# A change to a kernel

A Trainium2 kernel in raw Bass. Each change is traced through the code before it is run; then its result is given, and at the end why.

## The inputs

From the reference program:

~~~python
kernel_name = 'mk_decoder_postln_d1_seqx_r4_838ca9'
~~~

The reference program's inputs, by name, type and shape:

~~~text
x: float32 [2, 512, 1024]
ctx_4096: float32 [2, 1024, 1024]
L0_attn_in_proj_w: float32 [1024, 4096]
L0_attn_conv_w: float32 [2048, 4]
L0_attn_conv_b: float32 [2048]
L0_attn_x_proj_w: float32 [96, 2048]
L0_attn_dt_proj_w: float32 [2048, 64]
L0_attn_dt_bias: float32 [2048]
L0_attn_A_log: float32 [2048, 16]
L0_attn_D_param: float32 [2048]
L0_attn_out_proj_w: float32 [1024, 2048]
L0_attn_dt_ln_w: float32 [64]
L0_attn_B_ln_w: float32 [16]
L0_attn_C_ln_w: float32 [16]
L0_xattn_Wq: float32 [1536, 1024]
L0_xattn_Wk: float32 [384, 1024]
L0_xattn_Wv: float32 [384, 1024]
L0_xattn_Wo: float32 [1024, 1536]
L0_ffn_w1: float32 [3584, 1024]
L0_ffn_w1_scale: float32 [28, 8]
L0_ffn_w3: float32 [3584, 1024]
L0_ffn_w3_scale: float32 [28, 8]
L0_ffn_w2: float32 [1024, 3584]
L0_ffn_w2_scale: float32 [8, 28]
~~~

## The kernel

This version passes the check below. Parts that the changes do not touch are left out, as marked.

~~~python
from collections import namedtuple
from collections import namedtuple
from contextlib import ExitStack
import numpy as np
import concourse.bass as bass
from concourse import mybir
F32 = mybir.dt.float32
F32R = mybir.dt.float32r
ALU = mybir.AluOpType
ACT = mybir.ActivationFunctionType
AX_X = mybir.AxisListType.X
P = 128
B, L, H = 2, 512, 1024
TOK = B * L
HT = H // P
# ... lines 16 to 31 left out
class Phase:
# ... lines 33 to 36 left out
    def sem(self, name):
        self.sems.append(self.nc.alloc_semaphore(name))
# ... lines 39 to 50 left out
class Arena:
    def __init__(self, nc, phase, at=BASE):
        self.nc, self.phase, self.at = nc, phase, at
    def __call__(self, name, shape, dt=F32):
        size = 4
        for n in shape[1:]:
            size *= n
        size = (size + 31) // 32 * 32
        assert self.at + size <= TOP, (self.phase, name, self.at + size - TOP)
        t = self.nc.alloc_sbuf_tensor_at(f"{self.phase}_{name}", list(shape), dt, offset=self.at)
        self.at += size
        return t
    def align(self):
        self.at += (BASE - self.at) % LINE
        return self
def f32(ap):
    return ap.bitcast(F32)
def three_passes(nc, out, w_hi, w_lo, x_hi, x_lo, start, stop):
    nc.tensor.matmul(out, w_hi, x_hi, start=start, stop=False)
    nc.tensor.matmul(out, w_hi, x_lo, start=False, stop=False)
    return nc.tensor.matmul(out, w_lo, x_hi, start=False, stop=stop)
Projection = namedtuple("Projection", "sync scalar vector gpsimd tensor r_done dt_done")
Scan = namedtuple("Scan", "sync scalar vector gpsimd tensor load_parameters load_rows load_dt load_u load_xs product early")
class OutputSteps:
    AHEAD, ROUNDED = 2, 1
    def __init__(self, nc, res, d):
        def sem(n):
            return res.sem("step_" + n)
        self.nc, self.d = nc, d
        last = Arena(nc, "step", TOP - 4 * B * IT * L + 4 * 4 * 2 * L)
        self.a_hi, self.a_lo = ([last(f"{n}{s}", [P, L], F32R) for s in range(2)] for n in ("a_hi", "a_lo"))
        self.a, self.gate = ([last(f"{n}{s}", [P, L]) for s in range(2)] for n in ("a", "gate"))
        w0, w_hi0, w_lo0 = last("w0", [P, H]), last("w_hi0", [P, H], F32R), last("w_lo0", [P, H], F32R)
        self.w = [w0, last("w1", [P, H])]
        assert last.at <= TOP - 4 * B * IT * L + 4 * 4 * 2 * L + 4 * HT * TOK
        self.rest = last
        low = Arena(nc, "step", TOP - 4 * B * IT * L)
        self.wraw = [low("wraw0", [P, HT, KV * HD])]
        self.w_hi = [w_hi0, low("w_hi1", [P, H], F32R)]
        assert low.at <= TOP - 4 * B * IT * L + 4 * 4 * 2 * L
        self.wraw.append(last("wraw1", [P, HT, KV * HD]))
        self.w_lo = [w_lo0, last("w_lo1", [P, H], F32R)]
        self.a_ld = [sem(f"a_ld{s}") for s in range(2)]
        self.w_ld = [sem(f"w_ld{s}") for s in range(2)]
        self.silu_done, self.gated = sem("silu_done"), sem("gated")
        self.hi_done, self.lo_done, self.used = sem("hi_done"), sem("lo_done"), sem("used")
    def load(self, sp, n):
        s = n % 2
        if n >= 2:
            sp.wait_ge(self.lo_done, 2 * (n - 2) + 2)
        sp.dma_start(self.a[s][:], self.d["y"][IT + n]).then_inc(self.a_ld[s], 16)
        sp.dma_start(self.gate[s][:], self.d["z"][IT + n]).then_inc(self.a_ld[s], 16)
        sp.dma_start(self.w[s][:], self.d["w_out"][n]).then_inc(self.w_ld[s], 16)
    def silu(self, act, n):
        s = n % 2
        act.wait_ge(self.a_ld[s], 32 * (n // 2 + 1))
        self.nc.scalar.activation(self.gate[s][:], self.gate[s][:], ACT.Silu).then_inc(self.silu_done, 1)
    def product(self, pool, n):
        s = n % 2
        pool.wait_ge(self.silu_done, n + 1)
        self.nc.gpsimd.tensor_tensor(self.a[s][:], self.a[s][:], self.gate[s][:], ALU.mult).then_inc(self.gated, 1)
    def round(self, act, n):
        s = n % 2
        if n >= 2:
            act.wait_ge(self.used, n - 1)
        act.wait_ge(self.w_ld[s], 16 * (n // 2 + 1))
        self.nc.scalar.activation(self.w_hi[s][:], self.w[s][:], ACT.Copy).then_inc(self.hi_done, 1)
        act.wait_ge(self.gated, n + 1)
        self.nc.scalar.activation(self.a_hi[s][:], self.a[s][:], ACT.Copy).then_inc(self.hi_done, 1)
    def remainders(self, dve, n):
        s = n % 2
        dve.wait_ge(self.hi_done, 2 * n + 1)
        self.nc.vector.tensor_tensor(self.w_lo[s][:], self.w[s][:], f32(self.w_hi[s][:]), ALU.subtract).then_inc(self.lo_done, 1)
        dve.wait_ge(self.hi_done, 2 * n + 2)
        self.nc.vector.tensor_tensor(self.a_lo[s][:], self.a[s][:], f32(self.a_hi[s][:]), ALU.subtract).then_inc(self.lo_done, 1)
class FirstLoads:
    FROM, KT, KH = 112 * 1024, NH * HD // P, NH * HD // P // 2
    HEAD = B * NH - 6
    def __init__(self, nc, res):
        at = Arena(nc, "first", BASE + self.FROM)
        self.wo = at("wo", [P, self.KH, P])
        at = Arena(nc, "first", BASE + self.FROM + 4 * 2 * TOK)
        self.a = at("a", [P, self.KT, L])
        assert at.at <= BASE + self.FROM + 4 * HT * TOK
        at = Arena(nc, "first", BASE + self.FROM - 4 * self.KH * P)
        self.wo_next = at("wo_next", [P, self.KH, P])
        self.a_ld, self.wo_ld = res.sem("first_a_ld"), res.sem("first_wo_ld")
    def load(self, sp, d, attn):
        sp.dma_start(self.wo[:], d["w_o"][0]).then_inc(self.wo_ld, 16)
        sp.dma_start(self.wo_next[:], d["w_o"][1]).then_inc(self.wo_ld, 16)
        sp.dma_start(self.a[:], attn[:, :, 0].rearrange("i p l -> p i l")).then_inc(self.a_ld, 16)
def mamba_in(nc, res, d, ps_all, scan):
    sb = Arena(nc, "in")
# ... lines 144 to 149 stand in the diff
    x_hi = sb("x_hi", [P, HT, TOK], F32R)
# ... lines 151 to 158 stand in the diff
    xpw = sb("xpw", [P, IT, E])
    xpw_hi = [sb(f"xpw_hi{s}", [P, E], F32R) for s in range(2)]
    xpw_lo = [sb(f"xpw_lo{s}", [P, E], F32R) for s in range(2)]
    cw = sb("cw", [P, IT, KC])
    cb = sb("cb", [P, IT])
    lnw = sb("lnw", [E, 1])
    eps = sb("eps", [E, 1])
    meanw = sb("meanw", [E, E])
    zero = sb("zero", [P, P], F32R)
    xc_hi = [sb(f"xc_hi{s}", [P, B, L], F32R) for s in range(2)]
    xc_lo = [sb(f"xc_lo{s}", [P, B, L], F32R) for s in range(2)]
    ssm, sq, rms = acc[0][0:E], acc[1][0:E], pre[0][0:E]
    bcn, dtr = acc[0][R:E], pre[1][0:R + 1]
    tail = Arena(nc, "in_tail")
    ee, ll, dd = ([tail(f"{n}{s}", [P, B, L]) for s in range(ND)] for n in ("ee", "ll", "dd"))
    uu = [tail(f"uu{s}", [P, B, L]) for s in range(2)]
    assert tail.at <= BASE + 8 * HT * TOK
    assert sb.at <= TOP - 4 * B * IT * L
    ps, ps_dt = [ps_all[:, 0:2], ps_all[:, 2:4]], [ps_all[:, 4:6], ps_all[:, 6:8]]
    ps_xp, ps_ms = ps_dt[0][0:E], ps_dt[1][0:E]
    ps_x, ps_t = [ps_dt[0], ps_dt[1], ps[0]], ps[1]
    x_ld = [sem(f"x_ld{k}") for k in range(HT)]
    w_ld = [sem(f"w_ld{s}") for s in range(2)]
    z_st = [sem(f"z_st{s}") for s in range(2)]
    xc_st = sem("xc_st")
    par_ld, bc_st = sem("par_ld"), sem("bc_st")
    x_hi_done, x_lo_done = sem("x_hi_done"), sem("x_lo_done")
    w_hi_done, w_lo_done = sem("w_hi_done"), sem("w_lo_done")
    init_done, zeroed = sem("init_done"), sem("zeroed")
    main_done, conv_step = sem("main_done"), sem("conv_step")
    left = sem("left")
    xc_done, xc_hi_done, xc_lo_done = sem("xc_done"), sem("xc_hi_done"), sem("xc_lo_done")
    xpw_hi_done, xpw_done, xproj_done = sem("xpw_hi_done"), sem("xpw_done"), sem("xproj_done")
    ssm_done, sq_done, ms_done = sem("ssm_done"), sem("sq_done"), sem("ms_done")
    rms_done, rr_done, n_done = sem("rms_done"), sem("rr_done"), sem("n_done")
    dtw_ld = sem("dtw_ld")
    dt_st = [sem(f"dt_st{s}") for s in range(ND)]
    u_st = [sem(f"u_st{s}") for s in range(2)]
    bc_done, one_set = sem("bc_done"), sem("one_set")
    dt_mm, abs_done, e_done, l_done = sem("dt_mm"), sem("abs_done"), sem("e_done"), sem("l_done")
    t_done, c_done, r_done, dt_done, u_done = sem("t_done"), sem("c_done"), sem("r_done"), sem("dt_done"), sem("u_done")
    XP_LAST = IT + 1
    xc4 = xc[:].rearrange("p (b i) l -> p b i l", b=B)
    z, dt, u, xc_out = (d[n].rearrange("(b i) p l -> i p b l", b=B) for n in ("z", "dt", "u", "xc"))
    def sync(sp):
        def next_w(m, s):
            sp.wait_ge(w_lo_done, m + 1)
            sp.dma_start(w[s][:], d["w_in"][m + 2]).then_inc(w_ld[s], 16)
        def store_gate(m, s):
            sp.wait_ge(left, m + 2)
            sp.dma_start(z[m - IT], xz[s][:, :, KC - 1:]).then_inc(z_st[s], 16)
        def store_conv(m):
            sp.wait_ge(xc_done, m + 1)
            sp.dma_start(xc_out[m], xc4[:, :, m, :]).then_inc(xc_st, 16)
        for s in range(2):
            sp.dma_start(w[s][:], d["w_in"][s]).then_inc(w_ld[s], 16)
            for k in range(4 * s, 4 * s + 4):
                sp.dma_start(x[:, k], d["x_t"][k]).then_inc(x_ld[k], 16)
        sp.dma_start(cw[:], d["conv_w"]).then_inc(par_ld, 16)
        sp.dma_start(cb[:], d["conv_b"]).then_inc(par_ld, 16)
        sp.dma_start(xpw[:], d["x_proj"]).then_inc(par_ld, 16)
        sp.dma_start(meanw[:], d["mean_w"]).then_inc(par_ld, 16)
        sp.dma_start(lnw[0:R], d["dt_ln"]).then_inc(par_ld, 16)
        sp.dma_start(lnw[R:R + NS], d["b_ln"]).then_inc(par_ld, 16)
        sp.dma_start(lnw[R + NS:E], d["c_ln"]).then_inc(par_ld, 16)
        next_w(0, 0)
        next_w(1, 1)
        scan.load_parameters(sp)
        with sp.Fori(1, IT // 2) as j:
            for s in range(2):
                store_conv(2 * j + s - 2)
                next_w(2 * j + s, s)
        sp.wait_ge(w_lo_done, NT)
        sp.dma_start(dtw[:], d["dt_w"]).then_inc(dtw_ld, 16)
        for s in range(2):
            store_conv(IT - 2 + s)
        for s in range(2):
            store_gate(IT + s, s)
        sp.wait_ge(bc_done, 1)
        sp.dma_start(d["bc"].rearrange("b r l -> r b l"), bcn).then_inc(bc_st, 16)
# ... lines 239 to 251 left out
    def scalar(act):
        def split_w(s, load):
            act.wait_ge(w_ld[s], load)
            nc.scalar.activation(w_hi[s][:], w[s][:], ACT.Copy).then_inc(w_hi_done, 1)
# ... lines 256 to 314 left out
    def vector(dve):
        def split_w(s, n):
            dve.wait_ge(w_hi_done, n)
            nc.vector.tensor_tensor(w_lo[s][:], w[s][:], f32(w_hi[s][:]), ALU.subtract).then_inc(w_lo_done, 1)
# ... lines 319 to 393 left out
    def tensor(pe):
        def main(m, s, between=None, at=0):
            pe.wait_ge(w_lo_done, m + 1)
            pe.wait_ge(left, m)
            for k in range(HT):
# ... lines 399 to 401 left out
                for b in range(B):
                    c = slice(b * L, (b + 1) * L)
                    last = three_passes(nc, ps[s][:, b], w_hi[s][:, k], w_lo[s][:, k], x_hi[:, k, c], x_lo[:, k, c],
# ... lines 405 to 442 left out
def mamba_scan(nc, res, d, ps_all, steps):
# ... lines 444 to 460 left out
    for c in range(1, NCH):
        k, v, z = ([(kind, n * c - (kind == "z") * 2 + i, step) for i in range(n)]
                   for kind, n, step in (("k", KF, 8), ("v", CV, 8), ("z", 2, 4)))
        PLAN.append([k[0], v[0], z[0], k[1], v[1], z[1], k[2]])
    PLAN.append([("z", q, 4) for q in range(ZN, NZ)])
    PLAN.append([("o", m, 4 if m < 4 else 6) for m in range(HT)])
# ... lines 467 to 479 left out
    def at(k):
        return Arena(nc, "scan", BASE + 1024 * k)
    late = TOP - 4 * B * IT * L
    wk, wv = at(0)("wk", [P, HT, KW]), at(12)("wv", [P, HT, KW])
    cx = [at(24)("cx0", [P, HT, TOKS]), Arena(nc, "scan", at(112).at + 64)("cx1", [P, HT, TOKS])]
    ya = at(0)("ya", [P, IT, L])
    zs = Arena(nc, "scan", at(112).at + 64)("zs", [P, GN, L])
# ... lines 487 to 494 left out
    dbx_at = Arena(nc, "scan", at(96).at + 64)
    dbx = [dbx_at(f"dbx{s}", [P, 2 * L]) for s in range(SL)]
    par = Arena(nc, "scan", late - 6 * 1024)
# ... lines 498 to 502 left out
    last = Arena(nc, "scan", late)
# ... lines 504 to 999 left out
def project_norm_qkv(nc, res, d, ps, heads, steps):
    sb = Arena(nc, "mid")
# ... lines 1002 to 1017 left out
    o = Arena(nc, "mid_o", sb.at - 4 * HT * P * 4)("o", [P, HT, L])
# ... lines 1019 to 1029 left out
    sb.at = high
    sb.align()
# ... lines 1032 to 1284 left out
    def tensor(pe):
        def step(n):
            s, k = n % 2, n
            pe.wait_ge(steps.lo_done, 2 * n + 2)
            for m in range(HT):
                c = slice(m * P, (m + 1) * P)
                last = three_passes(nc, ps[:, m], steps.w_hi[s][:, c], steps.w_lo[s][:, c], steps.a_hi[s][:], steps.a_lo[s][:], k == 0, k == KT - 1)
# ... lines 1292 to 1372 left out
def attention(nc, res, d, ps, attn, ahead):
# ... lines 1374 to 1382 left out
    early = Arena(nc, "at", BASE + 4 * HT * TOK)
# ... lines 1384 to 1389 left out
    early.align()
    low = Arena(nc, "at")
# ... lines 1392 to 1398 left out
    late = Arena(nc, "at", TOP - 4 * 4 * HT * L + 1024).align()
# ... lines 1400 to 1467 left out
    def split_kv(act, w, part):
        s = w % 2
        if part < 3:
            c = slice(part * L, (part + 1) * L)
            act.wait_ge(k_ld, 16 * (w + 1))
            nc.scalar.activation(k_hi[s][0:HD, c], k[:, c], ACT.Copy).then_inc(k_hi_done, 1)
        else:
            c = slice((part - 3) * ST // 3, (part - 2) * ST // 3)
# ... lines 1476 to 1485 left out
    def round_first(act):
        act.wait_ge(set_done, SET)
        for part in range(3):
            split_kv(act, 0, part)
        round_queries(act, 0)
        for part in range(3, 6):
            split_kv(act, 0, part)
# ... lines 1493 to 1623 left out
        last.then_inc(t_mm, 1)
    def tensor(pe, banks_free):
        def scores(hd, t):
            s, e = hd // G % 2, hd % NQ
            n = ST * hd + t
            if n >= 2:
                pe.wait_ge(exp_done, n - 1)
            c = slice(t * P, (t + 1) * P)
            nc.tensor.matmul(ps_s[t % 2], k_hi[s][:, c], q_hi[e][:], start=True, stop=False)
            nc.tensor.matmul(ps_s[t % 2], k_hi[s][:, c], q_lo[e][:], start=False, stop=False)
            nc.tensor.matmul(ps_s[t % 2], k_lo[s][:, c], q_hi[e][:], start=False, stop=True).then_inc(s_mm, 1)
        def values(n):
            hd, t = divmod(n, ST)
            pe.wait_ge(p_lo_done, n + 1)
            if t == 0:
                pe.wait_ge(v_lo_done, hd // G + 1)
                if hd >= 2:
                    pe.wait_ge(on_done, 3 * (hd - 1))
            s = hd // G % 2
            three_passes(nc, ps_o[hd % 2], v_hi[s][:, t], v_lo[s][:, t], p_hi[t % NSL][:], p_lo[t % NSL][:],
                         t == 0, t == ST - 1).then_inc(pv_mm, 1)
        for hd in range(NHD):
            w, g = divmod(hd, G)
            pe.wait_ge(row_done, hd + 1)
            pe.wait_ge(q_lo_done, hd + 1)
            if g == 0:
                pe.wait_ge(k_lo_done, w + 1)
            for t in range(ST):
                if hd == 0:
                    banks_free(t)
                scores(hd, t)
                if ST * hd + t >= LAG:
                    values(ST * hd + t - LAG)
                if t in MAX_AT and hd + 1 < NHD:
                    maximum(pe, hd + 1, MAX_AT.index(t))
                if t == 10 and hd + 1 < NHD:
                    transposes(pe, hd + 1)
        for n in range(ST * NHD - LAG, ST * NHD):
            values(n)
    return Heads(sync, scalar, vector, gpsimd, tensor, load_first, set_first, round_first, split_first, row, reduce_max,
                 maximum, transposes, last_store, all_stored, scores_done, exponentials_done, remainders_done,
                 values_done, last_reciprocals, last_divide, divided)
def heads_and_feed_forward(nc, res, d, steps, carried, attn, out, ahead):
    ps = res.bank("heads_ps", [P, 8, L])[:]
    heads, forward = attention(nc, res, d, ps, attn, ahead), None
    early = Phase(nc)
    first = project_norm_qkv(nc, early, d, ps, heads, steps)
    with nc.Block() as block:
        @block.sync
        def _(sp):
            nonlocal forward
            first.sync(sp)
            heads.sync(sp, lambda: (early.release(), carried.release()))
            forward = attention_out_feed_forward(nc, res, d, ps, heads, attn, out, ahead)
            forward.sync(sp)
        @block.scalar
        def _(act):
            first.scalar(act)
            heads.scalar(act)
            forward.scalar(act)
        @block.vector
        def _(dve):
            first.vector(dve)
            heads.vector(dve)
            forward.vector(dve)
        @block.gpsimd
        def _(pool):
            first.gpsimd(pool)
            heads.gpsimd(pool)
            forward.gpsimd(pool)
        @block.tensor
        def _(pe):
            first.tensor(pe)
            heads.tensor(pe, lambda t: first.banks_free(pe, t))
            forward.tensor(pe)
def attention_out_feed_forward(nc, res, d, ps, heads, attn, out, ahead):
    KT = NH * HD // P
    KH = KT // 2
    NLB = 2 * HT
    HK = HT // 2
# ... lines 1704 to 1709 stand in the diff
    attn_at = Arena(nc, "ff_attn", sb.at)
    a_hi, a_lo = zip(*((attn_at(f"a_hi{b}", [P, KT, L], F32R), attn_at(f"a_lo{b}", [P, KT, L], F32R)) for b in range(B)))
    x_hi, x_lo, x_at = [None] * NM, [None] * NM, [0] * NM
    for q in (0, 5, 1, 2, 3, 4, 6):
        x_at[q] = sb.at
        x_hi[q], x_lo[q] = sb(f"x_hi{q}", [P, HK, L], F32R), sb(f"x_lo{q}", [P, HK, L], F32R)
    assert attn_at.at <= x_at[6]
    norm_at = Arena(nc, "ff_norm", x_at[6])
    sq = [norm_at(f"sq{s}", [P, 1, L]) for s in range(2)]
    sq1_at = Arena(nc, "ff_sq1", x_at[4])
    sq1 = [sq1_at(f"sq{m}", [P, 1, L]) for m in range(HT)]
    assert sq1_at.at <= x_at[6]
    std, rstd = ([norm_at(f"{n}{b}", [P, 1, L]) for b in range(B)] for n in ("std", "rstd"))
    mean_w, eps = norm_at("mean_w", [P, P]), norm_at("eps", [P, 2])
    assert norm_at.at <= BASE + ahead.FROM - 4 * KH * P
    wo = [None, ahead.wo_next]
    assert BASE + ahead.FROM == sb.at
    hs_at = Arena(nc, "ff_hs", x_at[0])
    hs_hi, hs_lo = zip(*((hs_at(f"hi{s}", [P, L], F32R), hs_at(f"lo{s}", [P, L], F32R)) for s in range(NX)))
    assert hs_at.at <= x_at[5]
    y_at = Arena(nc, "ff_sum", x_at[1])
    y2 = y_at("y", [P, HT, TOK])
    assert y_at.at <= x_at[3]
    sq_last = Arena(nc, "ff_sq", x_at[3])("sq_last", [P, HT, L])
    end_at = Arena(nc, "ff_end", x_at[6])
    sq2 = [end_at(f"sq{s}", [P, L]) for s in range(2)]
    total, total_sq, rstd2 = ([end_at(f"{n}{b}", [P, L]) for b in range(B)] for n in ("total", "total_sq", "rstd"))
    assert end_at.at <= sb.at
    act_at = Arena(nc, "ff_act", sb.at)
    hb, tt = ([act_at(f"{n}{i}", [P, L]) for i in range(4)] for n in ("h", "t"))
    w2 = act_at("w2", [P, 2, H])
    v = [act_at(f"v{i}", [P, L]) for i in range(4)]
    y = sb("y", [P, HT, TOK])
    assert act_at.at <= sb.at and sb.at <= TOP - 4 * 4 * HT * L + 1024
    a_raw = [ahead.a, Arena(nc, "ff_raw", sb.at)("a_raw", [P, KT, L])]
# ... lines 1745 to 1753 stand in the diff
    wo_hi, wo_lo = ([wo_at(f"wo_{part}{s}", [P, KH, P], F32R) for s in range(2)] for part in ("hi", "lo"))
    assert wo_at.at <= sb.at
    down_at = Arena(nc, "ff_down", sb.at)
    raw = [sb(f"raw{s}", [P, 2, HT, P]) for s in range(2)]
    ar, hr = ([down_at(f"{n}{s}", [P, L]) for s in range(NX)] for n in ("ar", "hr"))
    assert down_at.at <= sb.at
    scales = [sb(f"scale{n}", [P, FT * HT]) for n in range(3)]
    mean_w2, eps2 = sb("mean_w2", [P, P]), sb("eps2", [P, 2])
    ps_o = [ps[:, s] for s in range(2)]
    def norm(name, b, **how):
        return Norm(nc, res, name, y[:, :, b * L:(b + 1) * L], mean_w, eps, sq, std[b], rstd[b], ps[:, 4:5], ps[:, 5:6], **how)
    ln_x = [norm("ao0", 0, summed=True)]
    ln_x.append(norm("ao1", 1, like=ln_x[0], squares_of=sq1))
    def bank_s(h):
        return ps[:, 6 + h % 2].rearrange("p (k m) -> p k m", k=HK)
    order = [(0, 0), (0, 5), (1, 0), (1, 5)] + [(h, q) for q in (1, 2, 3) for h in range(2)] + [(0, 4), (0, 6), (1, 4), (1, 6)]
    RING = (2, 3, 0, 1, 4, 5)
    banks = [RING[n] for n in (0, 1, 2, 3, 4, 5, 0, 2, 0, 2, 1, 0, 3, 1)]
    first = len(order)
    order += [(h, q) for h in range(2, 2 * NJ) for q in range(NM)]
    NP = len(order)
    banks += [RING[n % 6] for n in range(first, NP)]
    at = {hq: n for n, hq in enumerate(order)}
    sums = [sum(q in (1, 2, 3, 4) for _, q in order[:n + 1]) for n in range(NP)]
    ND = NM * NJ
    pieces = [(q, k) for q in (0, 5, 1, 2, 3, 4, 6) for k in range(HK)]
    piece = {qk: n for n, qk in enumerate(pieces)}
    sets = ((0, 1, 2, 6), (3, 4, 5, 7))
    def raw_wo(n):
        return wo[n % 2] if n else ahead.wo
    def x_block(q, k):
        half, b = {0: (0, 0), 1: (0, 0), 2: (0, 0), 3: (1, 1), 4: (0, 1), 5: (1, 0), 6: (1, 0)}[q]
        return y[:, HK * half + k, b * L:(b + 1) * L]
    def bank(h, q):
        return ps[:, banks[at[h, q]]]
    def kept_p0(h):
        return u3 if h == 1 else p0
    def scaled(h, q):
        return 4 * h + {0: 1, 5: 2}.get(q, 4)
    def left(h, q):
        e, c = {0: (0, 0), 5: (0, 1), 6: (1, 1)}.get(q, (None, None))
        return bank_s(h) if e is None else raw[h % 2][:, e, HK * c:HK * (c + 1)]
    a_ld = [sem(f"a_ld{i}") for i in range(KT // 2)]
    wo_ld = [sem(f"wo_ld{s}") for s in range(2)]
    v_ld = [sem(f"v_ld{i}") for i in range(HK)]
    a_hi_done, a_lo_done = sem("a_hi_done"), sem("a_lo_done")
    wo_hi_done, wo_lo_done, wo_used = sem("wo_hi_done"), sem("wo_lo_done"), sem("wo_used")
    v_done, sc_ld = sem("v_done"), sem("sc_ld")
    x_hi_done, x_lo_done, xt_done = sem("x_hi_done"), sem("x_lo_done"), sem("xt_done")
    x_st = [sem(f"x_st{i}") for i in range(3)]
    raw_ld = [sem(f"raw_ld{s}") for s in range(2)]
    ws_done, s_done, w_hi_done, w_lo_done, mm = sem("ws_done"), sem("s_done"), sem("w_hi_done"), sem("w_lo_done"), sem("mm")
    p0_done, u2_done, u3_done, u4_done = sem("p0_done"), sem("u2_done"), sem("u3_done"), sem("u4_done")
    c11_done, c12_done, c21_done, c22_done = sem("c11_done"), sem("c12_done"), sem("c21_done"), sem("c22_done")
    sg11_done, sg12_done, sg21_done, sg22_done = sem("sg11_done"), sem("sg12_done"), sem("sg21_done"), sem("sg22_done")
    h11_done, h12_done, h21_done, h22_done = sem("h11_done"), sem("h12_done"), sem("h21_done"), sem("h22_done")
    t_done, h_st, t_st = sem("t_done"), sem("h_st"), sem("t_st")
    w2_ld, w2s_done, v_sum, ac_st = sem("w2_ld"), sem("w2s_done"), sem("v_sum"), sem("ac_st")
    ar_ld, hr_ld = ([sem(f"{n}_ld{s}") for s in range(NX)] for n in ("ar", "hr"))
    hs_hi_done, hs_lo_done = sem("hs_hi_done"), sem("hs_lo_done")
    y_ld, last_mm = sem("y_ld"), sem("last_mm")
    du_done, y11_done, y12_done, y21_done, y22_done = (sem(n) for n in ("du_done", "y11_done", "y12_done", "y21_done", "y22_done"))
    const2 = sem("const2")
    tot_done, mean_done, cen_done, sq_done, sq_used = ([sem(f"{n}{b}") for b in range(B)]
                                                       for n in ("tot_done", "mean_done", "cen_done", "sq_done", "sq_used"))
    var_done, std_done, rstd_done, out_done = ([sem(f"{n}{b}") for b in range(B)]
                                               for n in ("var_done", "std_done", "rstd_done", "out_done"))
    out_st = sem("out_st")
    out_pool, first_st = sem("out_pool"), sem("first_st")
    halves = [slice(i * L // 2, (i + 1) * L // 2) for i in range(2)]
    mean_bank, var_bank = (sets[1][2], sets[1][0]), (sets[1][3], sets[1][1])
    def y_tile(m, b):
        return y2[:, m, b * L:(b + 1) * L]
    def sync(sp):
        def load_a(b, pair):
            c = slice(2 * pair, 2 * pair + 2)
            sp.dma_start(a_raw[b][:, c], attn[c, :, b].rearrange("i p l -> p i l")).then_inc(a_ld[pair], 16)
        def load_v(i):
            c = slice(2 * i, 2 * i + 2)
            sp.dma_start(y[:, c], d["x1"][c].rearrange("m p t -> p m t")).then_inc(v_ld[i], 16)
# ... lines 1834 to 1951 left out
    def scalar(act):
# ... lines 1953 to 1975 left out
        def round_w(n):
# ... lines 1977 to 1987 left out
            nc.scalar.activation(w_hi[n % NW][:], left(h, q), ACT.Copy).then_inc(w_hi_done, 1)
# ... lines 1989 to 2005 left out
        def round_down(n):
            act.wait_ge(ar_ld[n % NX], 16 * (n // NX + 1))
            act.wait_ge(mm, NP + n - NW + 1)
            nc.scalar.activation(w_hi[(NP + n) % NW][:].rearrange("p k m -> p (k m)"), ar[n % NX][:],
# ... lines 2010 to 2119 left out
    def vector(dve):
# ... lines 2121 to 2156 left out
        def rest_w(n):
            h, q = order[n]
            dve.wait_ge(w_hi_done, n + 1)
            nc.vector.tensor_tensor(w_lo[n % NW][:], left(h, q), f32(w_hi[n % NW][:]), ALU.subtract).then_inc(w_lo_done, 1)
# ... lines 2161 to 2196 left out
        def rest_down(n):
            dve.wait_ge(w_hi_done, NP + n + 1)
            s = (NP + n) % NW
            nc.vector.tensor_tensor(w_lo[s][:].rearrange("p k m -> p (k m)"), ar[n % NX][:],
                                    f32(w_hi[s][:]).rearrange("p k m -> p (k m)"), ALU.subtract).then_inc(w_lo_done, 1)
# ... lines 2202 to 2467 left out
    def tensor(pe):
# ... lines 2469 to 2492 left out
        def product(n):
# ... lines 2494 to 2496 left out
            for k in range(HK):
                if h < 2:
                    pe.wait_ge(x_lo_done, piece[q, k] + 1)
                last = three_passes(nc, bank(h, q), w_hi[n % NW][:, k], w_lo[n % NW][:, k], x_hi[q][:, k], x_lo[q][:, k],
# ... lines 2501 to 2504 left out
        def down(n, i):
            r, k = divmod(n, NJ)
            return three_passes(nc, ps[:, sets[r % 2][i]], w_hi[(NP + n) % NW][:, i], w_lo[(NP + n) % NW][:, i],
# ... lines 2508 to 2632 left out
~~~

## The check

Each version is built for the chip and then run in the instruction-level simulator with its race detector on. The run must end, and the outputs must be finite and agree with the reference within bounds. A version can fail by a data race, a semaphore race, a deadlock, NaN or inf, wrong values, a read of memory that it has not written, or a refusal by the build. The simulator fills memory that was never written with NaN and refuses most reads of bytes that still belong to an earlier tile.

## Change 1, to the kernel above

~~~diff
--- before.py
+++ after.py
@@ -144,6 +144,7 @@
     def sem(n):
         return res.sem("in_" + n)
     NT = 2 * IT - ZN
+    STEP = 16
     ND = 4
     xc = nc.alloc_sbuf_tensor_at("xc", [P, B * IT, L], F32, offset=TOP - 4 * B * IT * L)
     x = sb("x", [P, HT, TOK])
@@ -151,8 +152,13 @@
     x_lo = Arena(nc, "in")("x_lo", [P, HT, TOK], F32R)
     dtw = Arena(nc, "in_dtw", sb.at)("dtw", [R + 1, IT, P])
     w = [sb(f"w{s}", [P, HT, P]) for s in range(2)]
-    w_hi = [sb(f"w_hi{s}", [P, HT, P], F32R) for s in range(2)]
-    w_lo = [sb(f"w_lo{s}", [P, HT, P], F32R) for s in range(2)]
+    w_hi, w_lo = [], []
+    for s in range(2):
+        sb.at += STEP
+        w_hi.append(sb(f"w_hi{s}", [P, HT, P], F32R))
+        sb.at += 2 * STEP
+        w_lo.append(sb(f"w_lo{s}", [P, HT, P], F32R))
+    sb.align()
     xz = [sb(f"xz{s}", [P, B, L + KC - 1]) for s in range(2)]
     acc = [sb(f"acc{s}", [P, B, L]) for s in range(2)]
     pre = [sb(f"pre{s}", [P, B, L]) for s in range(2)]
@@ -1704,6 +1710,7 @@
     NJ = FT // 2
     NM = 7
     NW, NX = 8, 4
+    STEP = 32
     sb = Arena(nc, "ff")
     def sem(n):
         return res.sem("ff_" + n)
@@ -1745,9 +1752,12 @@
     w_hi, w_lo = [], []
     for s in range(NW):
         if s == NW - 1:
-            wo_at = Arena(nc, "ff_wo", sb.at)
+            wo_at = Arena(nc, "ff_wo", sb.at).align()
         w_hi.append(sb(f"w_hi{s}", [P, HK, P], F32R))
+        sb.at += STEP
         w_lo.append(sb(f"w_lo{s}", [P, HK, P], F32R))
+        sb.at += STEP
+    sb.align()
     p0, u3 = sb("p0", [P, L]), sb("u3", [P, L])
     u2, u4 = ([sb(f"{n}{s}", [P, L]) for s in range(2)] for n in ("u2", "u4"))
     wo[0] = wo_at("wo0", [P, KH, P])
~~~

### Trace

1. The hunks in order.
 - Hunk 1 adds `STEP = 16` in `mamba_in`.
 - Hunk 2 places `w_hi0, w_lo0, w_hi1, w_lo1` with gaps of 16 and 32 bytes, then calls `sb.align()`. Everything later in arena `in` moves up: `xz`, `acc`, `pre`, `xpw`, ..., `xc_lo`.
 - Hunk 3 adds `STEP = 32` in `attention_out_feed_forward`.
 - Hunk 4 aligns `wo_at`, adds 32 bytes after each of the 16 `w_hi`/`w_lo` tiles, and aligns `sb`. Moved, besides the `w_hi`/`w_lo` tiles after the first: `p0, u3, u2, u4, wo0, wo_hi, wo_lo, raw, ar, hr, scales, mean_w2, eps2`.
 - No semaphore, instruction, PSUM bank or tile shape is altered.

2. Are the new lists equivalent under indexing? `w_hi.append(...)` leaves two tensors, and `w_hi[s][:, k]` and `f32(w_hi[s][:])` index them as before. Names and shapes are unchanged. Starts are multiples of 16 relative to BASE, and the element size is 4. The skill page on SBUF asks for starts at a multiple of the element size, so fp32 operands stay legal if BASE is itself aligned.

3. Arena `in` by bytes from BASE. `x` and `x_hi` take 8*1024*4 = 32768 each, so `w` starts at 65536. The two `w` tiles are 4096 each and end at 73728. In the old layout four more tiles end at 90112. In the new one `w_hi0` starts at 73744, `w_lo0` at 77872, `w_hi1` at 81984 and `w_lo1` at 86112, ending at 90208. `LINE` is not printed; with 64 or 128 the align gives 90240, a shift of 128 bytes. The shift is at least 96 for any value.

4. Does `dtw` reach `w_hi`? `dtw` starts at 65536, and its size is IT*128*4. With IT = 16 (inferred from H = 1024) this is 8192, ending at 73728. `w_hi0` now starts later, so this closes. `tail` holds 14 tiles of 4096 = 57344 bytes, below 65536; it is not moved.

5. Does `in` still fit? `xz` is 2*4128 (2*515*4 = 4120, rounded, with KC = 4). Old: `xz` 90112..98368, `acc` ..106560, `pre` ..114752. With R = 64 and NS = 16 inferred, E = 96: `xpw` 6144, hi and lo 1536, small tiles 256+64+32+32+384+512 = 1280, `xc_hi` and `xc_lo` 16384. The old end is 140096, the new 140224. In the feed-forward, `y` ends at 114688 + 32768 = 147456, and `sb.at <= TOP - 4 * 4 * HT * L + 1024` holds there in the passing code, so TOP - BASE >= 211968. The limit `TOP - 4*B*IT*L` is then at least 146432. The assert holds.

6. The first neighbour inside that range is `par = Arena(nc, "scan", late - 6 * 1024)`, at 140288 or more. `scan.load_parameters(sp)` runs while `in` tiles are live. The new end 140224 leaves 64 bytes if `LINE` is at most 128. This closes narrowly, on inferred E.

7. The scan places other tiles at constants that the diff does not move. `dbx_at` is `at(96).at + 64` = 98304 + 64 = 98368, exactly the old end of `xz`. `cx1` and `zs` start at `at(112).at + 64` = 114688 + 64 = 114752, exactly the old end of `pre[1]`. The odd 64 is what the two `xz` tiles take beyond 8192 (8256 = 8192 + 64). These constants are hand copies of the old boundaries.

8. What lies there now, with a shift of 128? `xz` is 90240..98496, so its last 128 bytes (the last elements of batch 1 in `xz[1]`) share 98368..98496 with `dbx0`. `pre[1]` is 110784..114880, so its last 128 bytes share 114752..114880 with `cx1` and `zs`. `dtr` is `pre[1][0:R + 1]`, so those bytes are the last columns of batch 1 of the operand named for the dt projection.

9. Are both sides live at once? `scan` is passed into `mamba_in`, and its tuple has `load_rows load_dt load_u load_xs product early`, so scan loads and products are issued by `mamba_in` itself. The tile behind old 114752 is `xpw`, free after the x_proj matmuls, whereas `dtr` comes later (normalisation, then dt matmuls `dt_mm`). A `cx1` or `zs` load needed no wait for the end of `dtr`. The issuing lines, 239 to 251 and the scan body, are left out, so the exact wait is not seen. A start at `pre`'s end instead of 112 KiB sharp suggests that `pre` had to be spared.

10. The same question for `dbx0`. `store_gate` reads `xz[s][:, :, KC - 1:]` by DMA on `z_st[s]`, whose last column is byte 4120 of the tile, with 8 bytes of padding. So the store reads the overlapped bytes. Whether the first `dbx` write follows `z_st` is not visible. The skill page on DMA states that only the full semaphore increment shows that a transfer is over, so queue order alone, with no wait, would not close it.

11. Feed-forward slots. Each slot is now 2048+32+2048+32 = 4160. Slot 7 starts at 147456 + 7*4160 = 176576, a multiple of 64. After slot 7 `sb.at` is 180736, also aligned. With KT = 12 and KH = 6 inferred, `wo0` and four parts take 15360: old 176128..191488, inside `u4[1]` (190464..192512). New: 176576..191936, and `u4[1]` is 190976..193024. Still inside the same tile. `a_raw[1]` is 147456..172032, inside slots 0 to 5 as before (slot 6 starts at 172416).

12. Feed-forward end: 180736 + 12288 = 193024, `raw` to 209408, `mean_w2` and `eps2` 544. That leaves 2016 bytes below 211968 for the three scales of 32*FT each. FT is unprinted; with FT = 28, from the 3584 rows of `L0_ffn_w1`, they need 2688 and the end is 212640. Under that reading the bound of 211968 alone does not show that this hunk fits. `down_at` equals `raw` in size, 16384.

13. Weighing. Hunk 4 keeps its overlays within the same tiles. Hunk 2 moves `xz` and `pre` across two fixed scan addresses that met the old boundaries to the byte, and no wait was added. The likely first failure is the race detector finding a scan load of `cx1`/`zs` against `dtr` reads, or a `dbx0` write against the gate store. A pass remains possible if the unseen waits happen to cover both. The forecast is a data race.

Verdict before the run: it fails with a data race (chance of passing: 27 in 100).

### Result

The version was refused by the build.

~~~text
AssertionError: SBUF tensor in_w_hi0_116 offset=90384 not aligned to 32
  line 2586, in phase: f(nc, res, *args)
  line 858, in mamba: first = mamba_in(nc, early, d, ps_all, scan)
  line 158, in mamba_in: w_hi.append(sb(f"w_hi{s}", [P, HT, P], F32R))
  line 60, in __call__: t = self.nc.alloc_sbuf_tensor_at(f"{self.phase}_{name}", list(shape), dt, offset=self.at)
~~~

## Trying a fix

The build refuses `in_w_hi0_116` at offset 90384, because a tensor offset must be a multiple of 32, and 90384 leaves a remainder of 16. The old `w_hi0` stood 73728 bytes above BASE. `sb.at += STEP` with the added `STEP = 16` makes that 73744, so BASE is 16640, itself a multiple of 32. `Arena.__call__` rounds only a tile's size to 32 and passes `self.at` on unrounded. `w_lo0` would stand at the same remainder, since `2 * STEP` adds 32. A repair by the gaps in `sb.at` alone has to make every gap a multiple of 32. Setting `STEP = 32` in `mamba_in` mends all four tiles and keeps the gaps, in the proportion of one to two. The feed-forward gaps use `STEP = 32` already and do not have this slip.

~~~diff
--- before.py
+++ after.py
@@ -145,5 +145,5 @@
         return res.sem("in_" + n)
     NT = 2 * IT - ZN
-    STEP = 16
+    STEP = 32
     ND = 4
     xc = nc.alloc_sbuf_tensor_at("xc", [P, B * IT, L], F32, offset=TOP - 4 * B * IT * L)
~~~

All four starts become multiples of 32, so this refusal goes. The gaps now total 192 bytes, and `xz` moves by 256 if `LINE` is 128. The end near 140352 stays under the arena's own limit, but the margin to `par` is not certain. `xz[1]` and `pre[1]` also reach over the fixed addresses of `dbx`, `cx1` and `zs`. A race that the refusal hid is therefore the main risk, together with the moved feed-forward tiles. Chance of passing: 45 in 100.

The patched version passed the check.

The run confirms that `STEP = 32` cures the refusal and that the check passes with `xz` and `pre` moved; the patched version was not run on a chip. The gaps stay, doubled to 32 and 64 bytes, but the 16-byte displacement is given up. "mends all four tiles" says too much: `w_hi1` (BASE + 81984) and `w_lo1` (BASE + 86112) were aligned already.

## Why change 1 failed

The allocator asks more than the operand's element-size rule: here the SBUF tensor's offset must be a multiple of 32, as the message puts it. Before the change, `size = (size + 31) // 32 * 32` protected these tiles. Every step of `self.at` between them was a rounded size, so an aligned start led to the next one. The final `sb.align()` comes after all four allocations, too late to help.

On a chip. The build refuses this version, so no program exists and nothing reaches a chip.

The trace in hindsight. Step 2 went wrong. It accepted "Starts are multiples of 16 relative to BASE" on the strength of the element-size rule. That rule governs an operand's start, not where the builder lets a tensor be allocated. Step 3 then printed 73744 and 77872 without dividing either by 32. The rounding in `Arena.__call__` hinted at the allocator's granularity, and `STEP = 32` in the other function keeps to it.

Steps 7 to 10 and 13 built the forecast on `xz` and `pre` sliding over `dbx_at` and `cx1`/`zs`. The patched version moves them too: its four tiles end at BASE + 90304 before the align, a shift of at least 192 bytes against the old 90112. The overlap of addresses is therefore in the patched version too, and its run reported no race. Step 13's forecast of a data race was wrong, and step 9's guess that `pre` had to be spared finds no support there. What orders the accesses to the shared bytes stands in left-out lines, so the printed code does not show why no race was reported. Step 11's range 176576..191936 leaves out that `wo_at` is now aligned: with a `LINE` of 128 it would be 176640..192000, which still ends within `u4[1]`.

To carry over. When a change adds bytes to an arena's running offset, take each following tensor's start modulo the allocator's 32 bytes, separately from the operand's element-size rule.
